# A change to a kernel

A Trainium2 kernel in raw Bass. Each change is traced through the code before it is run; then its result is given, and at the end why.

## The inputs

From the reference program:

~~~python
kernel_name = 'mk_decoder_preln_d2_seqx_r8_2b75ac'
~~~

The reference program's inputs, by name, type and shape:

~~~text
x: float32 [1, 1024, 128]
ctx_1024: float32 [1, 6404, 128]
L0_attn_Wq: float32 [128, 128]
L0_attn_bq: float32 [128]
L0_attn_Wk: float32 [128, 128]
L0_attn_bk: float32 [128]
L0_attn_Wv: float32 [128, 128]
L0_attn_bv: float32 [128]
L0_attn_Wfb: float32 [256, 128]
L0_attn_bfb: float32 [128]
L0_attn_Wo: float32 [128, 128]
L0_attn_bo: float32 [128]
L0_attn_g1: float32 [128]
L0_attn_b1: float32 [128]
L0_attn_g2: float32 [128]
L0_attn_b2: float32 [128]
L0_xattn_Wq: float32 [128, 128]
L0_xattn_bq: float32 [128]
L0_xattn_Wk: float32 [128, 128]
L0_xattn_bk: float32 [128]
L0_xattn_Wv: float32 [128, 128]
L0_xattn_bv: float32 [128]
L0_xattn_gamma: float32 [128]
L0_xattn_beta: float32 [128]
L0_ffn_w_freq_real: float32 [128, 128]
L0_ffn_w_freq_imag: float32 [128, 128]
L0_ffn_bias: float32 [128]
L1_attn_q_proj: float32 [128, 128]
L1_attn_k_proj: float32 [128, 128]
L1_attn_v_proj: float32 [128, 128]
L1_attn_o_proj: float32 [128, 128]
L1_xattn_W: float32 [128, 128]
L1_xattn_b: float32 [128]
L1_ffn_W1: float32 [8, 128, 512]
L1_ffn_b1: float32 [8, 512]
L1_ffn_W2: float32 [8, 512, 128]
L1_ffn_b2: float32 [8, 128]
L1_ffn_gate_W: float32 [128, 8]
L1_ffn_shared_W: float32 [128, 128]
L1_ffn_shared_b: float32 [128]
L1_ffn_gamma: float32 [128]
L1_ffn_beta: float32 [128]
~~~

## The kernel

This version passes the check below. Parts that the changes do not touch are left out, as marked.

~~~python
from contextlib import ExitStack
import concourse.bass as bass
from concourse import mybir
ALU = mybir.AluOpType
ACT = mybir.ActivationFunctionType
AX = mybir.AxisListType
F32 = mybir.dt.float32
F16 = mybir.dt.float16
BF16 = mybir.dt.bfloat16
P = 128
TOKENS = 1024
TT = TOKENS // P
HALF = 512
# ... lines 14 to 17 left out
HEADS, HD = 16, 8
GROUPS = 4
HPG = HEADS // GROUPS
STRIP = 32
EXPERTS, HIDDEN = 8, 512
HC = HIDDEN // P
RING = 5
STEP = 2 * RING
MASKED = -1.0e30
def decoder_kernel(nc, a, out):
    with ExitStack() as ctx:
        def sb(name, shape, dt=F32):
            return ctx.enter_context(nc.sbuf_tensor(name, shape, dt))
        def sem(name):
            return ctx.enter_context(nc.semaphore(name))
# ... lines 33 to 61 left out
        SQ_SRC = {"wfb_f": a["L0_attn_Wfb"][0:P, :], "wfb_r": a["L0_attn_Wfb"][P:2 * P, :],
# ... lines 63 to 85 left out
        s_x, s_sq, s_vec, s_mask, s_ctx, s_out = (sem(n) for n in (
            "x_loaded", "squares_loaded", "vectors_loaded", "masks_loaded", "context_loaded", "out_stored"))
        s_const = sem("constants_set")
        s_stats, s_aggr, s_var, s_rstd, s_normed, s_turned, s_xt = (sem(n) for n in (
            "norm_stats", "norm_aggregated", "norm_variance", "norm_rstd", "norm_applied", "norm_turned", "norm_xt"))
        s_ctx_turned, s_ctx_hi, s_ctx_lo = sem("context_turned"), sem("context_high"), sem("context_low")
        calls = {"norm": 0}
        def norm_stage(src, dst, eps, scale=1.0, bias=0.0, turn=True):
# ... lines 94 to 98 left out
            with nc.Block() as block:
                @block.vector
                def _(dve):
                    for t in range(TT):
                        dve.bn_stats(ST[:, t, :], src[:, t, :]).then_inc(s_stats, 1)
# ... lines 104 to 109 left out
                    for t in range(TT):
                        dve.tensor_scalar(dst[:, t, :], src[:, t, :], MV[:, t, 0:1], RS[:, t:t + 1],
# ... lines 112 to 116 left out
                if turn:
                    @block.tensor
                    def _(pe):
                        for t in range(TT):
                            pe.wait_ge(s_normed, n * TT + t + 1)
                            pe.transpose(PS[:, t // HT, (t % HT) * P:(t % HT + 1) * P], dst[:, t, :],
# ... lines 123 to 132 left out
        with nc.Block() as block:
            @block.sync
            def _(sp):
                sp.dma_start(X[:, :, :], a["x"][0].rearrange("(t p) d -> p t d", p=P)).then_inc(s_x, 16)
                for n in SQ:
                    src = SQ_SRC.get(n, a.get(n))
                    sp.dma_start(W[n][:, :], src).then_inc(s_sq, 16)
                sp.dma_start(IDB[:, :], a["ident_b"]).then_inc(s_mask, 16)
                sp.dma_start(MASKN[:, :], a["mask_n"]).then_inc(s_mask, 16)
                sp.dma_start(MASKT[:, :], a["mask_t"]).then_inc(s_mask, 16)
                sp.wait_ge(s_x, 16)
                sp.wait_ge(s_sq, 16 * len(SQ))
# ... lines 145 to 168 left out
        s_lp, s_lq, s_pad, s_prod, s_lsc, s_lev, s_lch, s_lexp, s_la, s_lz, s_lzc = (sem(n) for n in (
            "local_projected", "local_qkv", "local_padded", "local_products", "local_scores", "local_evacuated",
            "local_chain", "local_exp", "local_out", "local_joined", "local_join_copied"))
        with nc.Block() as block:
# ... lines 173 to 200 left out
            def _(act):
# ... lines 202 to 210 left out
                for j in range(3):
                    act.wait_ge(s_lch, 3 + j)
                    act.activation(PR[:, j, :], PR[:, j, :], ACT.Exp, scale=float(HD) ** -0.5).then_inc(s_lexp, 1)
# ... lines 214 to 252 left out
        s_lin, s_linb, s_ling, s_linx, s_lwait = (sem(n) for n in ("linear_done", "linear_biased", "linear_gelu", "linear_added", "linear_weights"))
# ... lines 254 to 290 left out
        with nc.Block() as block:
# ... lines 292 to 301 left out
            def part(b):
# ... lines 303 to 307 left out
            def _(act):
                for b in range(LOTS + 1):
                    src, cols = part(b)
                    act.wait_ge(s_ctx_turned, b + 1)
                    act.activation(CTH[:, cols], src, ACT.Copy).then_inc(s_ctx_hi, 1)
            @block.vector
            def _(dve):
                for b in range(LOTS + 1):
                    src, cols = part(b)
                    dve.wait_ge(s_ctx_hi, b + 1)
                    dve.tensor_tensor(CTL[:, cols], src, CTH[:, cols], ALU.subtract).then_inc(s_ctx_lo, 1)
        s_q, s_qs, s_qf, s_qh, s_ql, s_cb, s_cbs = (sem(n) for n in (
            "cross_q", "cross_q_biased", "cross_q_folded", "cross_q_high", "cross_q_low", "cross_key_bias", "cross_key_bias_kept"))
        s_sc, s_scc, s_mx, s_mxf, s_mt, s_mr, s_dg, s_mb = (sem(n) for n in (
            "cross_scores", "cross_scores_copied", "cross_max", "cross_max_joined", "cross_max_turned",
            "cross_max_rows", "cross_max_diagonal", "cross_max_spread"))
        s_sub, s_pr, s_pv, s_sv, s_sp, s_ot = (sem(n) for n in (
            "cross_shifted", "cross_probs", "cross_values", "cross_sum_vector", "cross_sum_pool", "cross_out_turned"))
        s_va, s_vb = sem("values_in_a"), sem("values_in_b")
        s_l, s_rl, s_on, s_of = sem("cross_sums"), sem("cross_sum_recip"), sem("cross_out"), sem("cross_finished")
# ... lines 328 to 367 left out
        def score_stage(h):
# ... lines 369 to 371 left out
            with nc.Block() as block:
                @block.tensor
                def _(pe):
                    def tile(i, u, first):
                        j = i * STEP + u
                        if not (first and u < SCORE_BANKS):
# ... lines 378 to 414 left out
                def _(dve):
                    def tile(i, u, first):
# ... lines 417 to 420 left out
                        if first and u < 2:
# ... lines 422 to 447 left out
        def value_stage(h):
# ... lines 449 to 451 left out
            with nc.Block() as block:
                @block.sync
                def _(sp):
                    def lot(i, k, first):
                        if not first:
                            sp.wait_ge(s_pv, base + (i - 1) * STEP + (k + 1) * RING)
                        src = ctx_main[:, bass.ds(i * STEP + k * RING, RING), :]
                        sp.dma_start(VR[:, k * RING:(k + 1) * RING, :], src).then_inc(s_va if k == 0 else s_vb, 16)
                    lot(0, 0, True)
                    lot(0, 1, True)
                    with sp.Fori(1, STEPS) as i:
# ... lines 463 to 465 left out
                def _(dve):
# ... lines 467 to 469 left out
                    def add(i, u, first):
# ... lines 471 to 475 left out
                        if first and k == 0:
# ... lines 477 to 480 left out
                    def step(i, first):
                        for u in range(STEP):
                            shift(i, u)
                            if u - 2 in DVE_SUMS:
                                add(i, u - 2, first)
                        for u in DVE_SUMS:
                            if u + 2 >= STEP:
                                add(i, u, first)
# ... lines 489 to 509 left out
                def _(pool):
                    sums = len(POOL_SUMS)
                    per = n * (STEPS * sums + 1)
                    def step(i, first):
                        for k, u in enumerate(POOL_SUMS):
# ... lines 515 to 517 left out
                            if first and k == 0:
# ... lines 519 to 530 left out
                def _(pe):
                    def step(i, first):
                        for u in range(STEP):
# ... lines 534 to 537 left out
                            pe.matmul(PS[:, 5, :], VR[:, u, :], BIG[:, bass.ds(j * HALF, HALF)],
                                      start=(first and u == 0), stop=False,
# ... lines 540 to 566 left out
                    for t in range(TT):
                        dve.wait_ge(s_on, n * TT + (t // HT + 1) * HT)
                        dve.tensor_scalar(NAT[:, t, :], PS[:, t // HT, (t % HT) * P:(t % HT + 1) * P],
                                          RL[:, t:t + 1], None, ALU.mult).then_inc(s_of, 1)
            xc["n"] += 1
        ROLES = ((0, 0), (0, 1), (1, 0), (0, 2), (2, 0), (1, 1))
        PAIRS_ALL = HEADS // 2
        HROWS = P // 2
        MAXROW = HD * len(ROLES)
        def work16(at, *shape):
            v = BIG[:, at:at + shape[0] * shape[1] // 2].bitcast(BF16)
            return v.rearrange("p (a b) -> p a b", b=shape[1])
        QS = work16(0, HEADS, TOKENS)
        KS = work16(8192, PAIRS_ALL, TOKENS)
        VA = work(12288, TT, HEADS, STRIP)
        PB = work(16384, 3 * HPG, HALF).rearrange("p (s i) q -> p s i q", i=HPG)
        QP = work16(16384, 3, TOKENS)
        KP = work16(17920, 3, TOKENS)
        AT3 = work(22528, GROUPS - 1, TOKENS)
        AT = [AT3[:, g, :] for g in range(GROUPS - 1)] + [OT[:, :]]
        RST = sb("RST", [P, 2, HALF])
        LOTS = 2 * GROUPS
        MXC = sb("MXC", [P, LOTS, HT, HPG, 2])
        MXN = sb("MXN", [P, HT, HPG])
        MXL = sb("MXL", [P, HT, HPG])
        MXP = sb("MXP", [P, HT, HPG, 3], BF16)
        MP = sb("MP", [3 * HPG, HALF], BF16)
        s_cq0, s_ck1, s_cv0 = (sem(n) for n in ("causal_q_cleared", "causal_k_ones", "causal_v_set"))
        TWO_ONES = 1.0 + 0x3F80 * 2.0 ** -23
        def clear_queries(pool):
            pool.memset(QS.bitcast(F32), 0.0).then_inc(s_cq0, 1)
        def ones_in_keys(pool, a):
            pool.memset(KS[HROWS * a + STRIP:HROWS * (a + 1), :, :].bitcast(F32), TWO_ONES).then_inc(s_ck1, 1)
        def ones_in_values(pool):
            pool.memset(VA, 0.0).then_inc(s_cv0, 1)
            pool.wait_ge(s_cv0, 1)
            pool.memset(VA[:, :, :, HD:HD + 1], 1.0).then_inc(s_cv0, 1)
        norm_stage(X, XN, 1e-5)
        query_stage(W["L0_xattn_Wq"][:, :], C["L0_xattn_bq"][:, 0:1], W["xwk_t"][:, :], C["L0_xattn_bk"][:, 0:1])
        for h in range(2):
            score_stage(h)
            value_stage(h)
        mix_stage(W["L0_xattn_Wv"][:, :], ones_in_values)
        s_ew = sem("elementwise_chain")
        ew = {"n": 0}
        def elementwise_stage(ops):
            with nc.Block() as block:
                @block.vector
                def _(dve):
                    for o, i0, i1, op in ops:
                        if ew["n"]:
                            dve.wait_ge(s_ew, ew["n"])
                        dve.tensor_tensor(o, i0, i1, op).then_inc(s_ew, 1)
                        ew["n"] += 1
        def over_tokens(row):
            return row[:, :].unsqueeze(1).broadcast_to([P, TT, P])
        N3, X3, XN3 = NAT[:, :, :], X[:, :, :], XN[:, :, :]
        elementwise_stage([(N3, N3, over_tokens(R["L0_xattn_bv"]), ALU.add), (N3, N3, XN3, ALU.add)])
        norm_stage(NAT, NAT, 1e-5, turn=False)
        elementwise_stage([(N3, N3, over_tokens(R["L0_xattn_gamma"]), ALU.mult),
                           (N3, N3, over_tokens(R["L0_xattn_beta"]), ALU.add), (X3, X3, N3, ALU.add)])
        s_fa, s_fac, s_fm, s_fmc = (sem(n) for n in ("mix_parts", "mix_parts_copied", "mix_matrix", "mix_matrix_copied"))
        with nc.Block() as block:
            block.gpsimd(clear_queries)
            @block.tensor
            def _(pe):
                pe.matmul(PS[:, 0, 0:P], W["wr"][:, :], W["cos"][:, :], start=True, stop=False)
                pe.matmul(PS[:, 0, 0:P], W["wi"][:, :], W["sin"][:, :], start=False, stop=True).then_inc(s_fa, 1)
                pe.matmul(PS[:, 1, 0:P], W["wi"][:, :], W["cos"][:, :], start=True, stop=False)
                pe.matmul(PS[:, 1, 0:P], W["wr"][:, :], W["nsin"][:, :], start=False, stop=True).then_inc(s_fa, 1)
                pe.wait_ge(s_fac, 2)
                pe.matmul(PS[:, 2, 0:P], AMT[:, 0, :], W["cos"][:, :], start=True, stop=False)
                pe.matmul(PS[:, 2, 0:P], AMT[:, 1, :], W["nsin"][:, :], start=False, stop=True).then_inc(s_fm, 1)
            @block.scalar
            def _(act):
                for k in range(2):
                    act.wait_ge(s_fa, k + 1)
                    act.activation(AMT[:, k, :], PS[:, k, 0:P], ACT.Copy).then_inc(s_fac, 1)
                act.wait_ge(s_fm, 1)
                act.activation(MIX[:, :], PS[:, 2, 0:P], ACT.Copy, scale=1.0 / P).then_inc(s_fmc, 1)
# ... lines 647 to 657 stand in the diff
                    eng.wait_ge(s_cq0, 1)
                for r in roles:
                    part = ROLES[r][side]
                    eng.wait_ge(done[part][0], done[part][1])
                    for a in range(2):
# ... lines 663 to 672 stand in the diff
                    w = W["wqc_t"] if u < 2 else W["wkc_t"]
                    pe.matmul(PS[:, u, :], w[:, :], XT[:, (u % 2) * HALF:(u % 2 + 1) * HALF], start=True,
                              stop=True).then_inc(s_cp, 1)
                for t in range(TT):
                    pe.matmul(PS[:, 4 + t // HT, (t % HT) * P:(t % HT + 1) * P], XT[:, t * P:(t + 1) * P],
                              W["wvc_t"][:, :], start=True, stop=True).then_inc(s_cp, 1)
            def parts(u):
                cols = slice((u % 2) * HALF, (u % 2 + 1) * HALF)
                return [(QP if u < 2 else KP)[:, k, cols] for k in range(3)]
            @block.scalar
            def _(act):
                for u in range(4):
                    act.wait_ge(s_cp, u + 1)
                    act.activation(parts(u)[0], PS[:, u, :], ACT.Copy).then_inc(s_ch, 1)
# ... lines 687 to 693 stand in the diff
                    dve.wait_ge(s_ch, u + 1)
                    if u >= 2:
                        dve.wait_ge(s_cl, u - 1)
                    dve.tensor_tensor(RST[:, u % 2, :], PS[:, u, :], parts(u)[0], ALU.subtract).then_inc(s_cr1, 1)
                def low(u):
                    dve.wait_ge(s_cm, u + 1)
                    dve.tensor_tensor(parts(u)[2], RST[:, u % 2, :], parts(u)[1], ALU.subtract).then_inc(s_cl, 1)
                rest(0)
                rest(1)
                low(0)
                rest(2)
                low(1)
                rest(3)
                low(2)
                low(3)
                dve.wait_ge(s_cv0, 2)
                for h in range(2):
                    dve.wait_ge(s_cp, 4 + (h + 1) * HT)
                    dve.tensor_copy(VA[:, h * HT:(h + 1) * HT, :, 0:HD],
                                    PS[:, 4 + h, :].rearrange("p (t h d) -> p t h d", h=HEADS, d=HD)
# ... lines 714 to 720 stand in the diff
        s_c2, s_c2e, s_c2v, s_c2a = (sem(n) for n in ("causal_scores", "causal_probs", "causal_mixed", "causal_mix_kept"))
        SHORT_AT_END = 2
# ... lines 723 to 728 stand in the diff
                           for i in range(HPG)]
            if lot >= 1:
                rows_of_lot.insert(TURN_AFTER, ("turn", lot - 1))
            ITEMS += rows_of_lot
            LAST_ROW.append(len(ITEMS))
        ITEMS.append(("turn", LOTS - 1))
        STEPS2 = [(lot, k) for lot, (g, h) in enumerate(LOT) for k in range((h + 1) * HT)]
        N2 = len(STEPS2)
        START2 = [STEPS2.index((lot, 0)) for lot in range(LOTS)]
        END2 = START2[1:] + [N2]
        def columns(h, k):
            first = max(0, k * P - h * HALF)
            return first, HALF - first
        def row_width(t, c):
            return min(HALF, (t + 1) * P - c * HALF)
        def item_work(item):
# ... lines 745 to 751 stand in the diff
                    steps = START2[lot] - 2 - n
                    if turn_at[lot] > done:
                        need = sum(item_work(i) for i in ITEMS[done:turn_at[lot]])
                        mine = columns(LOT[STEPS2[n][0]][1], STEPS2[n][1])[1]
                        span = sum(columns(LOT[STEPS2[m][0]][1], STEPS2[m][1])[1] for m in range(n, n + max(steps, 1)))
                        quota = max(quota, need * mine / span)
                upto = done
                while upto < len(ITEMS) and quota > 0:
                    quota -= item_work(ITEMS[upto])
                    upto += 1
                if len(ITEMS) - upto == 1:
# ... lines 763 to 769 stand in the diff
        with nc.Block() as block:
            @block.tensor
            def _(pe):
                def pass1(j):
                    item, b = ITEMS[j], BANK[j]
                    if USER_BEFORE[j] is not None:
                        pe.wait_ge(s_c1m, USER_BEFORE[j] + 1)
                    if item[0] == "turn":
                        pe.wait_ge(s_c1n, 3 * (item[1] + 1))
                        for t in range(HT):
                            mm = pe.matmul(PS[0:3 * HPG, b, t * P:(t + 1) * P],
                                           MXP[:, t, :, :].rearrange("p i k -> p (i k)"), IDB[:, :],
                                           start=True, stop=True)
                        mm.then_inc(s_c1, 1)
                        return
                    _, lot, t, c, i = item
                    g, width, diagonal = LOT[lot][0], row_width(t, c), c == t // HT
                    if diagonal:
                        pe.matmul(PS[:, b, width - P:width], IDB[:, :], MASKN[:, :], start=True, stop=False,
                                  skip_group_check=True)
                    pe.matmul(PS[:, b, 0:width], QS[:, g * HPG + i, t * P:(t + 1) * P],
                              KS[:, 2 * g + i // 2, c * HALF:c * HALF + width], start=not diagonal, stop=True,
                              skip_group_check=True).then_inc(s_c1, 1)
                def scores(n, pair):
                    lot, k = STEPS2[n]
                    g, h = LOT[lot]
                    first, width = columns(h, k)
                    diagonal = k * P >= h * HALF
                    if n >= 1:
                        pe.wait_ge(s_c2e, 2 * n + pair - 1)
                    b = 2 * pair
                    if diagonal:
                        for a in range(2):
                            pe.matmul(PS[:, b + a, 0:P], IDB[:, :], MASKT[:, :], start=True, stop=False,
                                      skip_group_check=True)
                    for a in range(2):
                        mm = pe.matmul(PS[:, b + a, 0:width], KS[:, 2 * g + pair, k * P:(k + 1) * P],
                                       QS[:, g * HPG + 2 * pair + a, h * HALF + first:(h + 1) * HALF],
                                       start=not diagonal, stop=True, skip_group_check=True)
                    mm.then_inc(s_c2, 1)
                def values(n):
                    lot, k = STEPS2[n]
                    g, h = LOT[lot]
                    first, width = columns(h, k)
                    if k == 0 and lot >= 1:
                        pe.wait_ge(s_c2a, lot)
                    pe.wait_ge(s_c2e, 2 * (n + 1))
                    for i in range(HPG):
                        mm = pe.matmul(PS[STRIP * i:STRIP * (i + 1), 6, first:HALF], VA[:, k, g * HPG + i, :],
# ... lines 819 to 825 stand in the diff
                for n in range(N2):
                    lot, k = STEPS2[n]
                    if k == 0:
                        pe.wait_ge(s_c1q, 16 * HPG * (lot + 1))
                    mine = WITH_STEP[n]
                    scores(n, 0)
                    for j in mine[:len(mine) // 2]:
                        pass1(j)
                    scores(n, 1)
                    for j in mine[len(mine) // 2:]:
                        pass1(j)
                    if n >= 1:
                        values(n - 1)
                values(N2 - 1)
            @block.scalar
            def _(act):
                def keep(lot):
                    g, h = LOT[lot]
                    act.wait_ge(s_c2v, END2[lot])
                    act.activation(AT[g][:, h * HALF:(h + 1) * HALF], PS[:, 6, :], ACT.Copy).then_inc(s_c2a, 1)
                for n in range(N2):
                    lot, k = STEPS2[n]
                    first, width = columns(LOT[lot][1], k)
                    for pair in range(2):
                        act.wait_ge(s_c2, 2 * n + pair + 1)
                        if n >= 3:
                            act.wait_ge(s_c2v, n - 2)
                        act.activation(PB[:, n % 3, 2 * pair:2 * pair + 2, 0:width],
                                       PS[:, 2 * pair:2 * pair + 2, 0:width], ACT.Exp,
                                       scale=float(HD) ** -0.5).then_inc(s_c2e, 1)
                    if k == 0 and lot >= 1:
                        keep(lot - 1)
                keep(LOTS - 1)
            @block.vector
            def _(dve):
                def join(lot):
                    dve.wait_ge(s_c1m, LAST_ROW[lot])
                    if lot >= 1:
                        dve.wait_ge(s_c1k, 3 * lot)
                    dve.tensor_tensor(MXL[:, :, :], MXC[:, lot, :, :, 0], MXC[:, lot, :, :, 1],
                                      ALU.max).then_inc(s_c1j, 1)
                for j, item in enumerate(ITEMS):
                    for lot in range(LOTS):
                        if LOT[lot][1] == 1 and j == LAST_ROW[lot] + 1:
                            join(lot)
                    dve.wait_ge(s_c1, j + 1)
                    if item[0] == "turn":
                        if item[1] >= 1:
                            dve.wait_ge(s_c1q, 16 * HPG * item[1])
                        dve.tensor_copy(MP[:, :], PS[0:3 * HPG, BANK[j], :]).then_inc(s_c1m, 1)
                        continue
                    _, lot, t, c, i = item
                    dve.tensor_reduce(MXC[:, lot, t % HT, i:i + 1, c], PS[:, BANK[j], 0:row_width(t, c)], AX.X,
                                      ALU.max).then_inc(s_c1m, 1)
            @block.gpsimd
            def _(pool):
                for lot, (g, h) in enumerate(LOT):
                    high, middle, low = (MXP[:, :, :, k] for k in range(3))
                    pool.wait_ge(s_c1m, LAST_ROW[lot])
                    if h == 1:
                        pool.wait_ge(s_c1j, sum(x[1] for x in LOT[:lot + 1]))
                        maxima = MXL[:, :, :]
                    else:
                        maxima = MXC[:, lot, :, :, 0]
                    pool.tensor_scalar(MXN[:, :, :], maxima, -1.0, None, ALU.mult).then_inc(s_c1k, 1)
                    if lot >= 1:
                        pool.wait_ge(s_c1m, ITEMS.index(("turn", lot - 1)) + 1)
                    pool.wait_ge(s_c1k, 3 * lot + 1)
                    pool.tensor_copy(high, MXN[:, :, :]).then_inc(s_c1n, 1)
                    pool.wait_ge(s_c1n, 3 * lot + 1)
                    pool.tensor_tensor(MXN[:, :, :], MXN[:, :, :], high, ALU.subtract).then_inc(s_c1k, 1)
                    pool.wait_ge(s_c1k, 3 * lot + 2)
                    pool.tensor_copy(middle, MXN[:, :, :]).then_inc(s_c1n, 1)
                    pool.wait_ge(s_c1n, 3 * lot + 2)
                    pool.tensor_tensor(MXN[:, :, :], MXN[:, :, :], middle, ALU.subtract).then_inc(s_c1k, 1)
                    pool.wait_ge(s_c1k, 3 * lot + 3)
                    pool.tensor_copy(low, MXN[:, :, :]).then_inc(s_c1n, 1)
                    if lot + 1 < LOTS:
                        pool.wait_ge(s_c1n, 3 * lot + 3)
            @block.sync
            def _(sp):
                for lot, (g, h) in enumerate(LOT):
                    sp.wait_ge(s_c1m, ITEMS.index(("turn", lot)) + 1)
                    if lot >= 1:
                        sp.wait_ge(s_c1q, 16 * HPG * lot)
                    for i in range(HPG):
                        row = HROWS * (i % 2) + MAXROW
                        sp.dma_start(QS[row:row + 3, g * HPG + i, h * HALF:(h + 1) * HALF],
                                     MP[3 * i:3 * (i + 1), :]).then_inc(s_c1q, 16)
        s_ct1, s_cr, s_ca, s_ct2, s_ca2, s_co, s_cx = (sem(n) for n in (
            "causal_turned", "causal_recip", "causal_divided", "causal_turned_back", "causal_turned_kept",
            "causal_out", "causal_added"))
        RN = sb("RN", [P, TT, HEADS])
        AN = work(16384, TT, P)
        ANT = work(17408, TOKENS)
        with nc.Block() as block:
            @block.tensor
            def _(pe):
                for t in range(TT):
                    if t >= 4:
                        pe.wait_ge(s_ca, t - 3)
                    for g in range(GROUPS):
# ... lines 928 to 943 left out
            def _(dve):
                for t in range(TT):
                    src = PS[:, t % 4, :].rearrange("p (h s) -> p h s", s=STRIP)
                    dve.wait_ge(s_ct1, t + 1)
                    dve.reciprocal(RN[:, t, :], src[:, :, HD]).then_inc(s_cr, 1)
                    dve.wait_ge(s_cr, t + 1)
                    dve.tensor_tensor(AN[:, t, :].rearrange("p (h d) -> p h d", d=HD), src[:, :, 0:HD],
                                      RN[:, t, :].unsqueeze(2).broadcast_to([P, HEADS, HD]),
# ... lines 952 to 979 left out
        s_gw, s_gl, s_gc, s_ge, s_ct, s_ctc, s_sg, s_b2 = (sem(n) for n in (
            "gate_loaded", "gate_logits", "gate_chain", "gate_exp", "combine_turned", "combine_kept",
            "shared_gelu", "bias_mixed"))
        with nc.Block() as block:
            @block.sync
            def _(sp):
                sp.dma_start(B2[0:EXPERTS, :], a["L1_ffn_b2"]).then_inc(s_gw, 16)
                sp.dma_start(GW, a["L1_ffn_gate_W"]).then_inc(s_gw, 16)
                sp.dma_start(LOW.rearrange("p a b -> p (a b)"), a["lower"].partition_broadcast(P)).then_inc(s_gw, 16)
                sp.wait_ge(s_gw, 48)
# ... lines 990 to 1072 left out
        s_wa, s_wb, s_h, s_hg, s_y, s_acc = (sem(n) for n in (
# ... lines 1074 to 1076 left out
        with nc.Block() as block:
            @block.sync
            def _(sp):
                def load(i, k, first):
                    if not first:
                        sp.wait_ge(s_y, HT * (UPP * (i - 1) + 2 * k + 2))
                    e = i * 2 + k
                    s = s_wa if k == 0 else s_wb
                    sp.dma_start(W1S[:, k, :], a["L1_ffn_W1"][bass.ds(e, 1), :, :].rearrange("e d h -> d (e h)")
                                 ).then_inc(s, 16)
                    sp.dma_start(W2S[:, k, :, :], a["L1_ffn_W2"][bass.ds(e, 1), :, :].rearrange(
                        "e (c p) d -> p (e c) d", p=P)).then_inc(s, 16)
                    sp.dma_start(B1S[:, k, :], a["b1_cols"][:, bass.ds(e * HC, HC)]).then_inc(s, 16)
                load(0, 0, True)
                load(0, 1, True)
                with sp.Fori(1, PAIRS) as i:
# ... lines 1093 to 1095 left out
            def _(pe):
                def hidden(i, k, first):
# ... lines 1098 to 1100 left out
                    for c in range(HC):
                        if not (first and k == 0):
# ... lines 1103 to 1115 left out
                def step(i, first):
                    for k in range(UPP):
                        hidden(i, k, first)
                        if k > 0:
                            output(i, k - 1, first and k - 1 < 2)
                        elif not first:
# ... lines 1122 to 1127 left out
            def _(act):
                def step(i, first):
                    for k in range(UPP):
                        slot, h = k // 2, k % 2
                        if not (first and k < 2):
# ... lines 1133 to 1154 left out
        with nc.Block() as block:
            @block.sync
            def _(sp):
                sp.dma_start(out[0].rearrange("(t p) d -> p t d", p=P), X[:, :, :]).then_inc(s_out, 16)
                sp.wait_ge(s_out, 16)
def kernel(**inputs):
# ... lines 1161 to 1168 left out
    for name, w in (("wqc_t", "L1_attn_q_proj"), ("wkc_t", "L1_attn_k_proj")):
        f[name] = f[w].reshape(HEADS // 2, 2, HD, P).transpose(1, 2, 0, 3).reshape(P, P).T
# ... lines 1171 to 1179 left out
    f["blocks"] = np.kron(np.eye(HEADS), np.ones((HD, HD))).astype(np.float32)
# ... lines 1181 to 1198 left out
~~~

## The check

Each version is built for the chip and then run in the instruction-level simulator with its race detector on. The run must end, and the outputs must be finite and agree with the reference within bounds. A version can fail by a data race, a semaphore race, a deadlock, NaN or inf, wrong values, a read of memory that it has not written, or a refusal by the build. The simulator fills memory that was never written with NaN and refuses most reads of bytes that still belong to an earlier tile.

## Change 1, to the kernel above

~~~diff
--- before.py
+++ after.py
@@ -647,11 +647,11 @@
         norm_stage(X, XN, 1e-5)
         linear_stage(MIX[:, :], R["L0_ffn_bias"][:, :], False, lambda pool: ones_in_keys(pool, 0))
         norm_stage(X, XN, 1e-5)
-        s_cp, s_ch, s_cr1, s_cm, s_cl, s_cv, s_cst = (sem(n) for n in (
+        s_cp, s_ch, s_cr1, s_cm, s_cl, s_cv, s_cst, s_cst2 = (sem(n) for n in (
             "causal_projected", "causal_high", "causal_rest", "causal_middle", "causal_low", "causal_values",
-            "causal_stacked"))
+            "causal_stacked", "causal_keys_high_stacked"))
         with nc.Block() as block:
-            def stack(eng, dst, src, side, roles, done):
+            def stack(eng, dst, src, side, roles, done, stacked):
                 if side:
                     eng.wait_ge(s_ck1, 2)
                 else:
@@ -663,10 +663,11 @@
                         row = HROWS * a + HD * r
                         to = dst[row:row + HD, :, :] if side else dst[row:row + HD, a:HEADS:2, :]
                         eng.dma_start(to, src[HROWS * a:HROWS * (a + 1), part, :]
-                                      ).then_inc(s_cst, 16)
+                                      ).then_inc(stacked, 16)
             @block.gpsimd
             def _(pool):
                 ones_in_keys(pool, 1)
+                stack(pool, KS, KP, 1, (0, 2, 4), ((s_ch, 4),), s_cst2)
             @block.tensor
             def _(pe):
                 for u in range(4):
@@ -687,7 +688,7 @@
                 for u in range(4):
                     act.wait_ge(s_cr1, u + 1)
                     act.activation(parts(u)[1], RST[:, u % 2, :], ACT.Copy).then_inc(s_cm, 1)
-                stack(act, KS, KP, 1, (0, 2, 4, 1, 5, 3), ((s_ch, 4), (s_cm, 4), (s_cl, 4)))
+                stack(act, KS, KP, 1, (1, 5, 3), ((s_ch, 4), (s_cm, 4), (s_cl, 4)), s_cst)
             @block.vector
             def _(dve):
                 def rest(u):
@@ -714,7 +715,7 @@
                                     ).then_inc(s_cv, 1)
             @block.sync
             def _(sp):
-                stack(sp, QS, QP, 0, (0, 1, 3, 2, 5, 4), ((s_ch, 2), (s_cm, 2), (s_cl, 2)))
+                stack(sp, QS, QP, 0, (0, 1, 3, 2, 5, 4), ((s_ch, 2), (s_cm, 2), (s_cl, 2)), s_cst)
         s_c1, s_c1m, s_c1j, s_c1k, s_c1n, s_c1q = (sem(n) for n in (
             "causal_rows", "causal_rows_used", "causal_row_max_joined", "causal_max_rest", "causal_max_part",
             "causal_q_with_max"))
@@ -723,6 +724,7 @@
         LOT = ([(g, 0) for g in range(GROUPS - SHORT_AT_END)] + [(g, 1) for g in range(GROUPS)]
                + [(g, 0) for g in range(GROUPS - SHORT_AT_END, GROUPS)])
         TURN_AFTER = 6
+        WHILE_TURNED = 10
         ITEMS, LAST_ROW = [], []
         for lot, (g, h) in enumerate(LOT):
             rows_of_lot = [("rows", lot, t, c, i) for t in range(h * HT, (h + 1) * HT) for c in range(h + 1)
@@ -745,7 +747,8 @@
             return 0 if item[0] == "turn" else row_width(item[2], item[3]) + 64
         def plan():
             turn_at = [ITEMS.index(("turn", lot)) + 1 for lot in range(LOTS)]
-            done, per_step = turn_at[0], []
+            ahead = turn_at[0] + WHILE_TURNED
+            done, per_step = ahead, []
             for n in range(N2):
                 quota = 0.0
                 for lot in range(LOTS):
@@ -763,7 +766,7 @@
                     upto += 1
                 per_step.append(range(done, upto))
                 done = upto
-            return turn_at[0], per_step
+            return ahead, per_step
         AHEAD, WITH_STEP = plan()
         BANK = [((4, 5, 7, 0, 1, 2, 3)[j % 7] if j < AHEAD else (4, 5, 7)[j % 3]) for j in range(len(ITEMS))]
         USER_BEFORE = [max([m for m in range(j) if BANK[m] == BANK[j]], default=None) for j in range(len(ITEMS))]
@@ -819,7 +822,8 @@
                                        PB[:, n % 3, i, 0:width], start=(k == 0),
                                        stop=(k == (h + 1) * HT - 1), skip_group_check=True)
                     mm.then_inc(s_c2v, 1)
-                pe.wait_ge(s_cst, 16 * 4 * len(ROLES))
+                pe.wait_ge(s_cst, 16 * 3 * len(ROLES))
+                pe.wait_ge(s_cst2, 16 * len(ROLES))
                 for j in range(AHEAD):
                     pass1(j)
                 pe.wait_ge(s_c1m, AHEAD)
~~~

### Trace

**Step 1. The hunks in order.**
- 647: adds semaphore `s_cst2`; `stack` gains the parameter `stacked`.
- 663: each stacking DMA increments `stacked`; Pool now calls `stack` for key roles 0, 2, 4 with `s_cst2`, from KP part 0 into KS.
- 687: Activation keeps key roles 1, 5, 3 on `s_cst`.
- 714: SP passes `s_cst`.
- 723: `WHILE_TURNED = 10`.
- 745, 763: `plan` starts at `turn_at[0] + 10` and returns it as AHEAD. This alters BANK, USER_BEFORE and WITH_STEP (PSUM banks 0-5 and 7).
- 819: PE waits for `s_cst` at 16*3*6 = 288 and `s_cst2` at 16*6 = 96.

**Step 2. Do the counts match the waits?** `stack` issues `for a in range(2)` per role. SP issues 6*2 = 12 DMAs and Activation 3*2 = 6, so `s_cst` ends at 18*16 = 288. Pool issues 3*2 = 6, so `s_cst2` ends at 96. Both waits ask for the full total. The Trainium skill's DMA page says that a partial count does not tell which bytes have landed; here no partial count is used. Before the change the total was 24*16 = 384 = 16*4*6, so no DMA is lost.

**Step 3. Does each moved role wait for the right part?** With side 1, `ROLES[r][1]` is 0, 1, 0, 2, 0, 1 for r = 0..5. Pool's roles 0, 2, 4 all use part 0, and `done[0]` is `(s_ch, 4)`; the one-entry tuple is never indexed past 0. Activation's roles 1, 5 use part 1 (`s_cm`, 4) and role 3 uses part 2 (`s_cl`, 4). The union is all six roles, each once. `s_ch` at 4 comes after `parts(3)[0]`, so both halves of KP part 0 are complete.

**Step 4. Can a Pool DMA hit the ones in KS?** `ones_in_keys` writes partitions 32-63 and 96-127. Role 4 lands at rows 32-39 and 96-103, inside that range. Pool's own memset precedes the DMA on the queue, but queue order is not completion, so a wait is needed. `if side: eng.wait_ge(s_ck1, 2)` supplies it: one increment from the linear stage, one from this block, both attached to the memsets. Roles 0 and 2 (rows 0-7, 16-23 and +64) do not meet the memset. Rows of different roles are disjoint across Pool and Activation.

**Step 5. Is the operand legal on Pool?** Source and destination are both bf16 views, so there is no cast and no transpose. The source is 64 partitions by 1024, the destination 8 partitions by 8 by 1024; partitions come from dim 0 on both sides. These are the same access patterns that Activation issued. Six DMAs of 64 runs of 2 KiB are a small load for the descriptor rings. VectorE's two-port modes can delay descriptor generation, which costs only time.

**Step 6. Do the earlier DMAs race with other users?** Pool now reads KP part 0 while Activation writes `parts(u)[1]` and VectorE reads `parts(u)[0]`: different parts, or reads on both sides. Later PB (16384 to 19456) covers KP at 17920. The first Exp into PB waits for `s_c2`, whose matmuls PE issues after `pe.wait_ge(s_cst2, ...)`. So DMA read, PE wait, matmul, Exp is a chain. KS reads in `pass1` also stand behind both waits.

**Step 7. Item numbers.** Lot 0 is (0,0): items 0-15, LAST_ROW[0] = 16. Lot 1 is (1,0): rows 16-21, turn 0 at 22, rows 23-32, LAST_ROW[1] = 33. Lot 2 is (0,1): rows 33-38, turn 1 at 39, rows 40-65, LAST_ROW[2] = 66. So `turn_at[0]` = 23 and AHEAD = 33, exactly the end of lot 1's rows.

**Step 8. Banks around the new boundary.** Items 23..32 use `(4,5,7,0,1,2,3)[j % 7]`: 23 takes bank 7, 24 takes 0, 27 takes 3, 28 takes 4, 32 takes 1. Each waits through USER_BEFORE: item 24 follows item 17 and waits for `s_c1m` at 18. Item 22 (turn, bank 5) has user 15 before it and waits for 16. Do score matmuls meet a VectorE read in banks 0-3? `scores(0, ...)` has no `s_c2e` wait, but `pe.wait_ge(s_c1m, AHEAD)` is now 33, so all reads have ended. Items 33, 34, 35 take banks 4, 5, 7, last used by 28, 29, 30, also consumed. Bank 6 is untouched.

**Step 9. Can the longer prefix hang?** Item 22 waits for `s_c1n` at 3. Pool's lot 0 needs only `s_c1m` at 16, with h = 0 and no join. VectorE at item 22 has `item[1]` = 0, so it skips the `s_c1q` wait. Items 23-32 need only VectorE, and the wait for 33 is met by items already issued. Nothing there depends on a score.

**Step 10. Does the maxima DMA of lot 0 race with the new ahead rows?** SP writes QS rows 48-50 and 112-114 of heads 0-3, columns 0-511, once `s_c1m` is 23. Items 23-32 read heads 4-7 (`g = 1`). Lot 0's row reads ended before item 22 was consumed. Lot 2 later reads heads 0-3 from column 512. All disjoint.

**Step 11. Plan, first trip.** For n = 0, lot 0 gives nothing (23 > 33 is false). Lot 1: need 4*576 + 2*192 = 2688, span 512 + 384 = 896, quota 1536. Lot 2: need 15360 + 2688 = 18048, span 2176, quota about 4246. Lot 3: 33408*512/5504, about 3108. The maximum 4246 takes items 33 to 45, 13 in all, so turn 1 (39) goes out in step 0, after `scores(0, 1)`. It waits for `s_c1n` at 6; Pool's lot 1 needs `s_c1m` at 33 and 23, both met. VectorE then waits for `s_c1q` at 64, already passed by PE at the start of step 0. START2[1] = 4, so the wait for 128 comes after turn 1.

**Step 12. Middle and last trips.** For lot 2, turn 72 follows the join that VectorE makes before item 67, needing `s_c1m` 66 and `s_c1k` 6; Pool's lot 1 gives the latter. In general, at n = START2[lot] - 3, `max(steps, 1)` is 1 and the quota is the whole need, so all rows ahead of a lot's turn are out by then; the turn itself has work 0 and, before lot 7, goes out with the next positive quota, still before its lot's `s_c1q` wait. For lot 7, `turn_at` equals `len(ITEMS)`, and `if len(ITEMS) - upto == 1: upto += 1` takes the last turn, so no item is left over. The row-maximum chain never waits for `s_c2e` or `s_c2v`, so a larger share per step cannot close a cycle.

**Step 13. Data reuse under the shifted order.** MXC has its own slice per lot. MXP for lot 1 is rewritten after `s_c1m` reaches 23, when turn 0 has been read. MP is rewritten after `s_c1q` at 64 per lot. These waits are by item index or by lot number, so they follow the new schedule unchanged.

**Step 14. Semaphore supply and sharing.** The printed semaphores number a little over a hundred against the 256 on the core, of which some are reserved. `s_cst2` has one issuing engine and one wait, at its final total; `s_cst` is waited on only at its total.

**Step 15. Weighing.** No fault was found. The riskiest new access is Pool's DMA into KS rows 32-39 and 96-103 and its later read by PE; it is closed by `eng.wait_ge(s_ck1, 2)` before and `pe.wait_ge(s_cst2, 16 * len(ROLES))` after. The second is the use of banks 0-3 by items 24-32, closed by `pe.wait_ge(s_c1m, AHEAD)`. The remaining doubt lies in how the builder treats the Pool DMA with unequal shapes. The forecast is that the version passes.

Verdict before the run: it passes the check (chance of passing: 90 in 100).

### Result

The version passed the check.

## Why change 1 passed

A near version failed with a semaphore race:

~~~text
SemaphoreRace: PE (I-3592) waits for semaphore $174 causal_queries_stacked >= 192, which can be met by SP (I-3537) (incremented it to 16), SP (I-3538) (incremented it to 32), SP (I-3540) (incremented it to 48), SP (I-3541) (incremented it to 64), SP (I-3543) (incremented it to 80), SP (I-3544) (incremented it to 96), SP (I-3546) (incremented it to 112), SP (I-3547) (incremented it to 128), SP (I-3549) (incremented it to 144), SP (I-3550) (incremented it to 160), SP (I-3552) (incremented it to 176), SP (I-3553) (incremented it to 192) and also by SP (I-3555) (incremented it to 208), SP (I-3556) (incremented it to 224), SP (I-3558) (incremented it to 240), SP (I-3559) (incremented it to 256),  [cut]
~~~

From that version to this one (the hunks that bear on the fault; one other is left out):

~~~diff
--- before.py
+++ after.py
@@ -648,30 +648,25 @@
         linear_stage(MIX[:, :], R["L0_ffn_bias"][:, :], False, lambda pool: ones_in_keys(pool, 0))
         norm_stage(X, XN, 1e-5)
-        s_cp, s_ch, s_cr1, s_cm, s_cl, s_cv, *s_cst = (sem(n) for n in (
+        s_cp, s_ch, s_cr1, s_cm, s_cl, s_cv, s_cst, s_cst2 = (sem(n) for n in (
             "causal_projected", "causal_high", "causal_rest", "causal_middle", "causal_low", "causal_values",
-            "causal_queries_stacked", "causal_keys_stacked"))
+            "causal_stacked", "causal_keys_high_stacked"))
         with nc.Block() as block:
-            def stack(eng, dst, src, side, roles, done):
+            def stack(eng, dst, src, side, roles, done, stacked):
                 if side:
                     eng.wait_ge(s_ck1, 2)
                 else:
                     eng.wait_ge(s_cq0, 1)
-                quarter = PAIRS_ALL // 2
-                for first in (0, quarter):
-                    for r in roles:
-                        part = ROLES[r][side]
-                        eng.wait_ge(done[part][0], done[part][1])
-                        for a in range(2):
-                            row = HROWS * a + HD * r
-                            from_row = HROWS * a + HD * first
-                            if side:
-                                to = dst[row:row + HD, first:first + quarter, :]
-                            else:
-                                to = dst[row:row + HD, 2 * first + a:2 * (first + quarter):2, :]
-                            eng.dma_start(to, src[from_row:from_row + HD * quarter, part, :]
-                                          ).then_inc(s_cst[side], 16)
+                for r in roles:
+                    part = ROLES[r][side]
+                    eng.wait_ge(done[part][0], done[part][1])
+                    for a in range(2):
+                        row = HROWS * a + HD * r
+                        to = dst[row:row + HD, :, :] if side else dst[row:row + HD, a:HEADS:2, :]
+                        eng.dma_start(to, src[HROWS * a:HROWS * (a + 1), part, :]
+                                      ).then_inc(stacked, 16)
             @block.gpsimd
             def _(pool):
                 ones_in_keys(pool, 1)
+                stack(pool, KS, KP, 1, (0, 2, 4), ((s_ch, 4),), s_cst2)
             @block.tensor
             def _(pe):
@@ -694,5 +689,5 @@
                     act.wait_ge(s_cr1, u + 1)
                     act.activation(parts(u)[1], RST[:, u % 2, :], ACT.Copy).then_inc(s_cm, 1)
-                stack(act, KS, KP, 1, (0, 2, 4, 1, 5, 3), ((s_ch, 4), (s_cm, 4), (s_cl, 4)))
+                stack(act, KS, KP, 1, (1, 5, 3), ((s_ch, 4), (s_cm, 4), (s_cl, 4)), s_cst)
             @block.vector
             def _(dve):
@@ -721,5 +716,5 @@
             @block.sync
             def _(sp):
-                stack(sp, QS, QP, 0, (0, 1, 3, 2, 5, 4), ((s_ch, 2), (s_cm, 2), (s_cl, 2)))
+                stack(sp, QS, QP, 0, (0, 1, 3, 2, 5, 4), ((s_ch, 2), (s_cm, 2), (s_cl, 2)), s_cst)
         s_c1, s_c1m, s_c1j, s_c1k, s_c1n, s_c1q = (sem(n) for n in (
             "causal_rows", "causal_rows_used", "causal_row_max_joined", "causal_max_rest", "causal_max_part",
@@ -829,10 +823,8 @@
                                        stop=(k == (h + 1) * HT - 1), skip_group_check=True)
                     mm.then_inc(s_c2v, 1)
-                for side in range(2):
-                    pe.wait_ge(s_cst[side], 16 * 2 * len(ROLES))
+                pe.wait_ge(s_cst, 16 * 3 * len(ROLES))
+                pe.wait_ge(s_cst2, 16 * len(ROLES))
                 for j in range(AHEAD):
                     pass1(j)
-                for side in range(2):
-                    pe.wait_ge(s_cst[side], 16 * 4 * len(ROLES))
                 pe.wait_ge(s_c1m, AHEAD)
                 for n in range(N2):
~~~

The easiest break is the handover from the stacking DMAs to PE's reads of QS and KS, now split over three issuing engines and two semaphores. What keeps it right is that each PE wait asks for the full total. `s_cst` gets 12 DMAs from SP and 6 from Activation, 18 * 16 = 288, the value of `pe.wait_ge(s_cst, 16 * 3 * len(ROLES))`. `s_cst2` gets 6 DMAs from Pool, 96, the value of `pe.wait_ge(s_cst2, 16 * len(ROLES))`. No subset reaches a full total, so each wait means that every DMA has landed.

The near version stacked in two halves. The 24 DMAs from SP added up to 384 on the queries' semaphore, and PE waited first for `16 * 2 * len(ROLES)` = 192, meant as "first half landed". The message says that this wait can be met by I-3537 to I-3553 "and also by" I-3555 and later DMAs, which belong to the second half. One issuing queue does not help: the Trainium skill's page on DMA says that completion is not FIFO per issuing engine and that DMAs in flight on one semaphore can fill each other's count. The rule comes from the message and that page.

The new Pool DMAs into KS rows 32-39 and 96-103 are ordered after both memsets by `eng.wait_ge(s_ck1, 2)`.

On a chip. No chip run of this version is shown, and a pass in the simulator leaves that open.

The trace in hindsight. The forecast was right. Step 2 decided it: every wait for the stacking DMAs stands at its full total (288 and 96). Steps 4 and 8 close the other real risks, the memset under role 4 and banks 0-3 at the new boundary.

Step 11 is false in "items 33 to 45, 13 in all". The quota of about 4246 is used up by 2688 (items 33 to 39), 384 (40, 41) and three items of 576 (42, 43, 44), so the step takes items 33 to 44, 12 in all. Turn 1 still follows `scores(0, 1)`, since six items go before it.

The pass settles, for build and simulator, the doubt in step 15 over the Pool DMA with unequal shapes. No deciding step rested on left-out lines.

To carry over. When stacking DMAs are split over engines or semaphores, recount the increments on each semaphore and check that the consumer's wait equals the full total, or that each increment it does not count is ordered after the wait or after the increments it counts; a wait for half of the DMAs in flight can be met by the other half, even from one issuing queue.
